# A change to a kernel

A Trainium2 kernel in raw Bass. Each change is traced through the code before it is run; then its result is given, and at the end why.

## The inputs

From the reference program:

~~~python
kernel_name = 'mk_macaron_d1_jaxref_r8_6294f9'
~~~

The reference program's inputs, by name, type and shape:

~~~text
L0_attn_u: float32 [2, 1024, 512]
L0_attn_Lambda_ri: float32 [64, 2]
L0_attn_p_ri: float32 [64, 2]
L0_attn_q_ri: float32 [64, 2]
L0_attn_Vc_ri: float32 [64, 64, 2]
L0_attn_Ct_ri: float32 [1, 64, 2]
L0_attn_Bp: float32 [64, 1]
L0_attn_D: float32 [1]
L0_attn_log_step: float32 [1]
L0_ffn_gate_q: int32 [1376, 512]
L0_ffn_gate_scale: float32 [1376]
L0_ffn_gate_A: float32 [512, 32]
L0_ffn_gate_B: float32 [32, 1376]
L0_ffn_up_q: int32 [1376, 512]
L0_ffn_up_scale: float32 [1376]
L0_ffn_up_A: float32 [512, 32]
L0_ffn_up_B: float32 [32, 1376]
L0_ffn_down_q: int32 [512, 1376]
L0_ffn_down_scale: float32 [512]
L0_ffn_down_A: float32 [1376, 32]
L0_ffn_down_B: float32 [32, 512]
~~~

## The kernel

This version passes the check below. Parts that the changes do not touch are left out, as marked.

~~~python
from contextlib import ExitStack
import concourse.bass as bass
from concourse import mybir
ALU = mybir.AluOpType
ACT = mybir.ActivationFunctionType
F32, F16, I32 = mybir.dt.float32, mybir.dt.float16, mybir.dt.int32
P = 128
Q_ZERO, Q_STEP, LR_SCALE, EPS = 7.5, 0.005, 0.02, 1e-5
Z_SCALE = 2.0 ** 11
A_SCALE = B_SCALE = 2.0 ** 8
P_SCALE = 2.0 ** 4
H_SCALE = 2.0 ** 2
CHUNKS = [(0, 2), (2, 5), (5, 8), (8, 11)]
def s4_macaron(nc, x_d, state_d, step_d, gq_d, uq_d, dq_d, scales_d, ds_d, a_d, b_d, da_d, db_d,
               omega_d, opk_d, tab_d, out_d):
    T, H = x_d.shape
    I = gq_d.shape[1]
    R = b_d.shape[0] // 4
    NS = state_d.shape[0]
    KH = H // P
    M = -(-I // P)
    LAST = I - (M - 1) * P
    SUBS = T // P
    TILES = T // 512
    TS = 4
    L = H
    rows = [P] * (M - 1) + [LAST]
    EVEN, ODD = (M + 1) // 2, M // 2
    x_v = x_d.rearrange("(s p) h -> p s h", p=P)
    out_v = out_d.rearrange("(s p) h -> p s h", p=P)
    def uses(n, m):
        return n * (EVEN if m % 2 == 0 else ODD) + m // 2
    with ExitStack() as ctx:
        def sb(name, shape, dt=F32):
# ... lines 35 to 41 stand in the diff
        DQ = (M + 1) // 2
# ... lines 43 to 51 stand in the diff
        scales = sb("scales", [P, 2, M])
        d_scale = sb("d_scale", [P, H])
# ... lines 54 to 59 stand in the diff
        veps = sb("veps", [P, TS, 1])
        rstd = sb("rstd", [P, TS, 1])
        minus_half = sb("minus_half", [P, SUBS])
        c_stats = sb("c_stats", [P, 6])
        c_meanvar = sb("c_meanvar", [P, 2])
        c_nmean = sb("c_nmean", [P, SUBS])
        c_bias = sb("c_bias", [P, SUBS])
        c_veps = sb("c_veps", [P, SUBS])
        c_rstd = sb("c_rstd", [P, SUBS])
        zs = sb("zs", [P, 2, H])
        z16 = sb("z16", [P, TS, 2, H], F16)
        p_stack = sb("p_stack", [P, 2, 2, 4, R], F16)
        ident = sb("ident", [P, P])
        ident16 = sb("ident16", [P, P], F16)
        state = sb("state", [NS, 9 + 2 * NS])
        lam, pv, lv, bp, vct = (state[:, 0:2], state[:, 2:4],
                                state[:, 4:8].rearrange("n (i c) -> n i c", i=2),
                                state[:, 8:9], state[:, 9:9 + 2 * NS].rearrange("n (c m) -> n c m", c=2))
        step_in = sb("step_in", [P, 2])
        nlam = sb("nlam", [NS, 2])
        a_step = sb("a_step", [NS, 3])
        rr = sb("rr", [NS, 2, 2])
        omega_im = sb("omega_im", [NS, L])
        w1 = sb("w1", [NS, 8])
        w2 = sb("w2", [NS, 8])
        vt = sb("vt", [NS, 2, 2])
# ... lines 86 to 89 left out
        ones = sb("ones", [1, P])
        k_max = sb("k_max", [1, 1])
        k_scale = sb("k_scale", [P, 2])
# ... lines 93 to 113 left out
        tg, tu, g32, u32, silu, h32 = parts(work, [(P, 2, 512)] * 6)
        b_raw, a_raw = parts(work, [(P, 2, I), (P, KH, 2 * R)])
        da_raw, db_raw = parts(hT, [(P, M, R), (P, H)], start=raw_at)
        den, dsq, res = parts(dq_raw, [(NS, 2, L), (NS, 2, L), (NS, 2, L)])
        tab, omega_re = parts(gq_raw, [(P, 2, KH, L), (NS, 2, L)])
        phase, ptmp, toep, dtmp, dsum, czT_low = parts(
# ... lines 120 to 122 left out
        cz16 = cz16.bitcast(F16).rearrange("p (j a h) -> p j a h", j=TS, a=2)
        czT = [t.bitcast(F16).rearrange("p (j a k t) -> p j a k t", j=TS, a=2, k=KH)
               for t in (czT_low, czT_high)]
        toep16 = toep16.bitcast(F16).rearrange("p (a m) -> p a m", a=2)
# ... lines 127 to 135 left out
        s_kin = sem("s4_inputs_loaded")
# ... lines 137 to 143 left out
        s_dcast = sem("down_cast")
# ... lines 145 to 149 left out
        s_dhi = sem("low_rank_down_hi_ready")
        s_dw = sem("low_rank_down_ready")
        s_k = sem("dve_s4_step")
        s_kp = sem("pool_s4_step")
# ... lines 154 to 159 stand in the diff
        s_phase = sem("s4_phase_ready")
        s_toep = sem("s4_toeplitz_mm")
        s_tcopy = sem("s4_toeplitz_copied")
        s_masked = sem("s4_toeplitz_masked")
        s_max = sem("s4_toeplitz_max")
        s_maxmm = sem("s4_max_everywhere")
        s_split = sem("s4_toeplitz_split")
        class Ffn:
            def __init__(self):
                def s(what):
                    return sem(f"ffn_{what}")
# ... lines 171 to 173 left out
                self.zs, self.zhi, self.z16 = s("zs"), s("z_hi"), s("z16")
                self.tp0, self.xT0 = s("first_x_transposed"), s("first_xT_ready")
                self.xT = [s(f"xT_sub{j}_ready") for j in range(4)]
# ... lines 177 to 183 stand in the diff
                self.d_mm, self.d_read = two("d_mm"), two("d_read")
                self.dl_mm, self.dsum, self.x_out = s("dl_mm"), s("dsum"), s("x_updated")
        f = Ffn()
        c_agg, c_var, c_rs, c_nb = (sem("conv_aggregated"), sem("conv_var"), sem("conv_rstd"),
                                    sem("conv_bias"))
        c_zs, c_zhi = sem("conv_zs"), sem("conv_z_hi")
        c_z16, c_z16_rest = sem("conv_first_z16"), sem("conv_other_z16")
# ... lines 191 to 197 stand in the diff
        def after(eng, semaphore, count):
            if not isinstance(count, int) or count > 0:
                eng.wait_ge(semaphore, count)
        def p_bank(n, j):
            return bank[4 + j % 3] if isinstance(n, int) and n == 0 else bank[1]
# ... lines 203 to 207 left out
        block = ctx.enter_context(nc.Block())
# ... lines 209 to 211 left out
        def _(sp):
# ... lines 213 to 224 left out
            sp.dma_start(da_raw, da_d).then_inc(s_lrd, 16)
            sp.dma_start(db_raw, db_d).then_inc(s_lrd, 16)
            sp.dma_start(d_scale[:, :], ds_d.partition_broadcast(P)).then_inc(s_lrd, 16)
            sp.dma_start(dq_raw[:, :, :],
                         dq_d[0:DQ * P, :].rearrange("(m p) h -> p m h", p=P)).then_inc(s_dq[0], 16)
            sp.dma_start(state[:, :], state_d).then_inc(s_kin, 16)
            sp.dma_start(omega_im[:, :], omega_d[2, :].partition_broadcast(NS)).then_inc(s_kin, 16)
            sp.dma_start(opk[:, :, :], opk_d).then_inc(s_kin, 16)
            sp.dma_start(X[:, 2 * TS:SUBS, :], x_v[:, 2 * TS:SUBS, :]).then_inc(s_xrest[1], 16)
            sp.wait_ge(s_dcast, DQ)
            sp.dma_start(dq_raw[:, 0:M - 1 - DQ, :],
                         dq_d[DQ * P:(M - 1) * P, :].rearrange("(m p) h -> p m h", p=P)).then_inc(s_dq[1], 16)
            sp.dma_start(dq_raw[0:LAST, M - 1 - DQ, :], dq_d[(M - 1) * P:I, :]).then_inc(s_dq[1], 16)
            sp.wait_ge(s_gcast, len(CHUNKS))
            sp.dma_start(tab, tab_d.rearrange("c (k p) m -> p c k m", p=P)).then_inc(s_tab, 16)
            sp.dma_start(omega_re, omega_d[0:2, :].partition_broadcast(NS)).then_inc(s_tab, 16)
            def transpose(n, what, j):
                cols = slice(j * P, (j + 1) * P)
                if what == "x":
                    sp.wait_ge(f.z16, n * TS + j + 1)
                    sp.sem_inc(s_released, 1)
                    sp.dma_start(xT[:, :, :, cols].rearrange("p a k t -> p (a k) t"),
                                 z16[:, j, :, :].rearrange("p a h -> p (a h)"), transpose=True)\
                        .then_inc(f.xT[j], 16)
                else:
                    sp.wait_ge(f.p_stack, n * TS + j + 1)
                    sp.sem_inc(s_released, 1)
                    sp.dma_start(PT[:, :, cols], p_stack[:, j % 2, :, :, :].rearrange("p g a r -> p (g a r)"),
                                 transpose=True).then_inc(f.PT[j % 2], 16)
            def transposes(n):
                sp.wait_ge(f.ul_mm, n * M)
# ... lines 256 to 277 left out
            with sp.Fori(0, SUBS) as s:
                sp.wait_ge(f.x_out, s + (SUBS + 1))
                sp.dma_start(out_v[:, bass.ds(s, 1), :], X[:, bass.ds(s, 1), :]).then_inc(s_out, 16)
            sp.wait_ge(s_out, 16 * SUBS)
        @block.gpsimd
        def _(pool):
            pool.memset(minus_half[:, :], -0.5).then_inc(s_const, 1)
            pool.memset(ones[:, :], 1.0).then_inc(s_const, 1)
            pool.memset(ident[:, :], 0.0).then_inc(s_const, 1)
            pool.memset(ident16[:, :], 0.0).then_inc(s_const, 1)
# ... lines 288 to 305 left out
            def link(ins):
                steps[0] += 1
                ins.then_inc(s_kp, 1)
                pool.wait_ge(s_kp, steps[0])
            def s4_norms_real():
                pool.wait_ge(s_kin, 48)
# ... lines 312 to 314 left out
                link(pool.tensor_scalar(a_step[:, 1:2], a_step[:, 0:1], 2.0, None, ALU.mult))
                link(pool.tensor_tensor(a_step[:, 2:3], nlam[:, 0:1], a_step[:, 1:2], ALU.subtract))
                pool.tensor_scalar(den[:, 0, :], omega_re[:, 0, :], a_step[:, 1:2], None, ALU.mult)
                pool.tensor_scalar(dsq[:, 0, :], omega_re[:, 1, :], nlam[:, 0:1], None, ALU.mult)
                link(pool.tensor_scalar(dsq[:, 1, :], omega_im[:, :], lam[:, 1:2], None, ALU.mult))
                link(pool.tensor_tensor(den[:, 0, :], den[:, 0, :], dsq[:, 0, :], ALU.add))
                link(pool.tensor_tensor(den[:, 0, :], den[:, 0, :], dsq[:, 1, :], ALU.add))
            def s4_norms_imag():
                pool.tensor_scalar(den[:, 1, :], omega_im[:, :], a_step[:, 2:3], None, ALU.mult)
                link(pool.tensor_scalar(dsq[:, 1, :], omega_re[:, 1, :], nlam[:, 1:2], None, ALU.mult))
                link(pool.tensor_tensor(den[:, 1, :], den[:, 1, :], dsq[:, 1, :], ALU.add))
                pool.tensor_tensor(dsq[:, 0, :], den[:, 0, :], den[:, 0, :], ALU.mult)
                link(pool.tensor_tensor(dsq[:, 1, :], den[:, 1, :], den[:, 1, :], ALU.mult))
# ... lines 328 to 332 left out
            pool.tensor_scalar(ub_w[:, :], b_raw[:, 1, :], B_SCALE, 0.0, ALU.mult, ALU.add).then_inc(s_bhi[1], 1)
            for c in range(1, len(CHUNKS)):
                cast_gate(c)
            for m in range(M):
                if m == DQ:
# ... lines 338 to 344 stand in the diff
            tile_rstds(1, range(3, TS))
            s4_norms_imag()
            with pool.Fori(2, TILES) as n:
# ... lines 348 to 355 left out
            def conv_low(i):
                b, j = i % 2, i % TS
                pool.wait_ge(c_zhi, i + 1)
                pool.tensor_tensor(cz16[:, j, 1, :], czs[:, b, :], cz16[:, j, 0, :], ALU.subtract)\
                    .then_inc(c_z16_rest, 1)
            conv_rstds(0, slice(0, SUBS - TS))
            pool.wait_ge(s_tcopy, 1)
            pool.affine_select(out=toep[:, 0:P], in_=toep[:, 0:P], compare_op=ALU.is_ge, fill=0.0, base=0,
                               pattern=[[1, P]], channel_multiplier=-1).then_inc(s_masked, 1)
            for i in range(TS, SUBS):
                conv_low(i)
                if i == 2 * TS - 1:
                    conv_rstds(1, slice(SUBS - TS, SUBS))
                if i - TS - 1 in LN_STEP:
                    q = LN_STEP[i - TS - 1]
                    ln_rstd(SUBS + q, q)
            with pool.Fori(TILES + 1, 2 * TILES) as n:
                tile_rstds(n)
        @block.scalar
        def _(act):
# ... lines 376 to 379 left out
            nc.scalar.activation(a_step[:, 0:1], step_in[0:NS, 0:1], ACT.Exp, scale=-1.0).then_inc(s_exp, 1)
            def p_high(n, j):
                act.wait_ge(f.p_mm, n * TS + j + 1)
                if isinstance(n, int) and n * TS + j < TS + 2:
                    after(act, f.p_t0, n * TS + j - 1)
                else:
                    act.wait_ge(f.PT[j % 2], (n - 1) * 32 + j // 2 * 16)
                for slot, part in ((0, 0), (3, 0), (2, 1)):
                    last = nc.scalar.activation(
                        p_stack[:, j % 2, :, slot, :],
                        p_bank(n, j)[:, part * 2 * R:(part + 1) * 2 * R].rearrange("p (g r) -> p g r", g=2),
                        ACT.Copy, scale=P_SCALE / (Z_SCALE * A_SCALE))
                last.then_inc(f.p_hi, 1)
            def p_out(j):
                act.wait_ge(f.p_t0, j + 1)
# ... lines 395 to 405 stand in the diff
                                     bank[bank_t][:, :].bitcast(F16).rearrange("p (a k t) -> p a k t", a=2, k=KH),
                                     ACT.Copy).then_inc(f.xT0, 1)
            def scaled(out, in_, g, m):
                return nc.scalar.activation(out, in_, ACT.Copy, scale=scales[0:rows[m], g, m:m + 1])
            def h_high(n, m):
                b, r = m % 2, rows[m]
                act.wait_ge(f.h[b], uses(n, m) + 1)
                nc.scalar.activation(hT[0:r, m, 0, :], h32[0:r, b, :], ACT.Copy, scale=H_SCALE)\
                    .then_inc(f.hhi[b], 1)
            def tile(n, more, s4=False):
                for m in range(M):
                    b, r, k = m % 2, rows[m], uses(n, m)
                    act.wait_ge(f.g_mm, n * M + m + 1)
                    after(act, f.g[b], k)
                    scaled(tg[0:r, b, :], bank[0][0:r, :], 0, m).then_inc(f.tg[b], 1)
                    if m:
                        h_high(n, m - 1)
                    act.wait_ge(f.u_mm, n * M + m + 1)
                    after(act, f.u[b], k)
                    scaled(tu[0:r, b, :], bank[1][0:r, :], 1, m).then_inc(f.tu[b], 1)
                    act.wait_ge(f.g[b], k + 1)
                    after(act, f.h[b], k)
                    nc.scalar.activation(silu[0:r, b, :], g32[0:r, b, :], ACT.Silu).then_inc(f.silu[b], 1)
# ... lines 429 to 441 stand in the diff
                b, j = i % 2, i % TS
                act.wait_ge(c_nb, 1 + i // (SUBS - TS))
                if i >= 2:
                    wait_z16(act, i - 2)
                nc.scalar.activation(czs[:, b, :], X[:, i, :], ACT.Identity, bias=c_bias[:, i:i + 1],
                                     scale=c_rstd[:, i:i + 1]).then_inc(c_zs, 1)
                act.wait_ge(c_zs, i + 1)
                if i >= TS:
                    before = i - TS
                    act.wait_ge(c_zT[before % (2 * TS)], before // (2 * TS) * 16 + 16)
                nc.scalar.activation(cz16[:, j, 0, :], czs[:, b, :], ACT.Copy).then_inc(c_zhi, 1)
            def cast_up(c):
                act.wait_ge(s_q[c], 32)
                cols = slice(CHUNKS[c][0] * P, min(CHUNKS[c][1] * P, I))
                nc.scalar.activation(uw[:, :, cols], uq_raw[:, :, cols], ACT.Copy, bias=-Q_ZERO)\
# ... lines 457 to 461 left out
            nc.scalar.activation(gb_w[:, :], b_raw[:, 0, :], ACT.Copy, scale=B_SCALE).then_inc(s_bhi[0], 1)
# ... lines 463 to 484 left out
            with act.Fori(TILES + 1, 2 * TILES - 1) as n:
                tile(n, True)
            tile(2 * TILES - 1, False)
        @block.vector
        def _(dve):
# ... lines 490 to 497 left out
            def ln_apply(n, j, s):
                b, k = j % 2, n * TS + j
                after(dve, f.z16, k - 1)
                dve.wait_ge(f.rstd, k + 1)
                V.tensor_scalar(zs[:, b, :], at(s), meanvar[:, j, 0:1], rstd[:, j, :],
                                ALU.subtract, ALU.mult).then_inc(f.zs, 1)
                dve.wait_ge(f.zs, k + 1)
                if isinstance(n, int) and n == 1:
                    dve.wait_ge(f.tp0, j + 1)
                else:
                    after(dve, f.xT[j], (n - 1) * 16)
                V.tensor_copy(z16[:, j, 0, :], zs[:, b, :]).then_inc(f.zhi, 1)
                dve.wait_ge(f.zhi, k + 1)
                V.tensor_tensor(z16[:, j, 1, :], zs[:, b, :], z16[:, j, 0, :], ALU.subtract)\
                    .then_inc(f.z16, 1)
            def p_split(n, j):
                dve.wait_ge(f.p_hi, n * TS + j + 1)
                V.scalar_tensor_tensor(p_stack[:, j % 2, :, 1, :],
# ... lines 516 to 525 stand in the diff
                V.scalar_tensor_tensor(hT[0:r, m, 1, :], h32[0:r, b, :], H_SCALE, hT[0:r, m, 0, :],
                                       ALU.mult, ALU.subtract).then_inc(f.hlo[b], 1)
            def down_read(n, j):
# ... lines 529 to 535 stand in the diff
                s = k - base * TS
# ... lines 537 to 543 stand in the diff
                if base == 0:
                    dve.drain()
                    V.bn_stats(c_stats[:, :], at(s))
                    dve.drain()
                    V.bn_aggr(c_meanvar[:, :], c_stats[:, :]).then_inc(c_agg, 1)
                    dve.wait_ge(c_agg, s + 1)
                    V.tensor_scalar(c_nmean[:, bass.ds(s, 1)], c_meanvar[:, 0:1], -1.0, None, ALU.mult)
                    V.tensor_scalar(c_veps[:, bass.ds(s, 1)], c_meanvar[:, 1:2], EPS, 1.0 / Z_SCALE ** 2,
                                    ALU.add, ALU.mult).then_inc(c_var, 1)
            def tile(n, base, more, s4=False):
                c = LR_SCALE / (P_SCALE * B_SCALE)
                k0 = (n + 1) * TS
                x0 = k0 - base * TS
                for m in range(M):
                    b, r, k = m % 2, rows[m], uses(n, m)
                    dve.wait_ge(f.tg[b], k + 1)
                    dve.wait_ge(f.gl_mm, n * M + m + 1)
                    after(dve, f.silu[b], k)
                    V.scalar_tensor_tensor(g32[0:r, b, :], bank[2][0:r, :], c, tg[0:r, b, :],
# ... lines 563 to 565 left out
                    if isinstance(n, int) and n == 0 and m == 1:
                        dve.wait_ge(s_xrest[0], 16)
                    if isinstance(n, int) and n == 0 and m == 2:
                        down_b()
                    if isinstance(n, int) and n == 0 and m == 4:
                        down_a()
                    dve.wait_ge(f.tu[b], k + 1)
                    dve.wait_ge(f.ul_mm, n * M + m + 1)
                    after(dve, f.h[b], k)
                    V.scalar_tensor_tensor(u32[0:r, b, :], bank[3][0:r, :], c, tu[0:r, b, :],
# ... lines 576 to 578 left out
                    after(dve, f.hlo[b], k)
                    V.tensor_tensor(h32[0:r, b, :], silu[0:r, b, :], u32[0:r, b, :], ALU.mult)\
                        .then_inc(f.h[b], 1)
                    if more and m in (1, 3, 6, 8):
                        j = (1, 3, 6, 8).index(m)
                        ln_stats(k0 + j, j, x0 + j)
                    if more and m in (5, 7):
                        j = (5, 7).index(m)
                        ln_apply(n + 1, j, x0 + j)
                    if s4:
# ... lines 589 to 595 left out
                            s4_roots()
                        if m in (6, 8):
                            s4_phase(m - 6, m - 4)
                h_low(n, M - 1)
# ... lines 600 to 617 stand in the diff
                    for i in range(TS):
                        conv_low(i)
                        if i == 1:
                            s4_split()
                if isinstance(n, int) and n == 0:
# ... lines 623 to 628 stand in the diff
                dve.wait_ge(s_lr, 16)
                V.tensor_scalar(a_w[:, :, 0:2 * R], a_raw, A_SCALE, None, ALU.mult).then_inc(s_ahi, 1)
                dve.wait_ge(s_ahi, 1)
                V.scalar_tensor_tensor(a_w[:, :, 2 * R:4 * R], a_raw, A_SCALE, a_w[:, :, 0:2 * R],
                                       ALU.mult, ALU.subtract).then_inc(s_aw, 1)
            def low_rank_b(g):
                w, last = (gb_w, ub_w)[g], slice(3 * R, 4 * R)
                dve.wait_ge(s_bhi[g], 1)
                V.scalar_tensor_tensor(w[last, :], b_raw[last, g, :], B_SCALE, w[last, :],
                                       ALU.mult, ALU.subtract).then_inc(s_bw, 1)
            def down_b():
                dve.wait_ge(s_lrd, 48)
                last = slice(3 * R, 4 * R)
                V.tensor_scalar(d_scale[:, :], d_scale[:, :], 0.5 * Q_STEP / H_SCALE, None, ALU.mult)
                V.tensor_scalar(db_w[:, :], db_raw, B_SCALE, None, ALU.mult).then_inc(s_dhi, 1)
                dve.wait_ge(s_dhi, 1)
# ... lines 645 to 655 stand in the diff
                steps[0] += 1
                ins.then_inc(s_k, 1)
                dve.wait_ge(s_k, steps[0])
# ... lines 659 to 665 stand in the diff
                    V.tensor_scalar(vt[:, 0, :], rr[:, 1, :], li, None, ALU.mult)
                    link(V.tensor_scalar(vt[:, 1, :], rr[:, 0, :], li, None, ALU.mult))
                    V.scalar_tensor_tensor(w1[:, 2 * i:2 * i + 2], rr[:, 0, :], lr, vt[:, 0, :],
                                           ALU.mult, ALU.add)
                    link(V.scalar_tensor_tensor(w1[:, 4 + 2 * i:6 + 2 * i], rr[:, 1, :], lr, vt[:, 1, :],
                                                ALU.mult, ALU.subtract))
                V.tensor_scalar(w2[:, 0:4], w1[:, 4:8], -1.0, None, ALU.mult)
                V.tensor_copy(w2[:, 4:8], w1[:, 0:4])
            def s4_inverse(half):
                dve.wait_ge(s_den, 1)
                cols = slice(half * L // 2, (half + 1) * L // 2)
# ... lines 677 to 682 left out
            def product(o, ar, ai, br, bi):
# ... lines 684 to 686 left out
                link(V.tensor_tensor(cw[:, 15, :], ai, br, ALU.mult))
                V.tensor_tensor(cw[:, o, :], cw[:, 12, :], cw[:, 13, :], ALU.subtract)
                link(V.tensor_tensor(cw[:, o + 1, :], cw[:, 14, :], cw[:, 15, :], ALU.add))
            def s4_sums():
                dve.wait_ge(s_cauchy, 1)
                link(V.tensor_copy(cs[:, :, :], bank[5][:, 0:8 * KH].rearrange("p (k c) -> p k c", c=8)))
# ... lines 693 to 695 left out
                link(V.tensor_scalar(cw[:, 4, :], cw[:, 4, :], 1.0, None, ALU.add))
            def s4_roots():
                V.tensor_tensor(cw[:, 6, :], cw[:, 4, :], cw[:, 4, :], ALU.mult)
                link(V.tensor_tensor(cw[:, 7, :], cw[:, 5, :], cw[:, 5, :], ALU.mult))
                link(V.tensor_tensor(cw[:, 6, :], cw[:, 6, :], cw[:, 7, :], ALU.add))
                link(V.reciprocal(cw[:, 7, :], cw[:, 6, :]))
                V.tensor_tensor(cw[:, 8, :], cw[:, 4, :], cw[:, 7, :], ALU.mult)
                link(V.scalar_tensor_tensor(cw[:, 9, :], cw[:, 5, :], -1.0, cw[:, 7, :],
                                            ALU.mult, ALU.mult))
                product(10, cw[:, 2, :], cw[:, 3, :], cw[:, 8, :], cw[:, 9, :])
                V.tensor_tensor(cw[:, 0, :], cs[:, :, 0], cw[:, 10, :], ALU.subtract)
                link(V.tensor_tensor(cw[:, 1, :], cs[:, :, 4], cw[:, 11, :], ALU.subtract))
                link(V.tensor_scalar(cw[:, 2:4, :], cw[:, 0:2, :], 2.0 / (L * Z_SCALE), None, ALU.mult))
            def s4_phase(k0, k1):
                dve.wait_ge(s_tab, 32)
                for k in range(k0, k1):
                    at_r, at_i = cw[:, 2, k:k + 1], cw[:, 3, k:k + 1]
                    cos, sin = tab[:, 0, k, 0:P], tab[:, 1, k, 0:P]
                    V.tensor_scalar(ptmp[:, 0, :], sin, at_i, None, ALU.mult)
                    link(V.tensor_scalar(ptmp[:, 1, :], cos, at_i, None, ALU.mult))
                    V.scalar_tensor_tensor(phase[:, 0, k, :], cos, at_r, ptmp[:, 0, :], ALU.mult, ALU.add)
                    link(V.scalar_tensor_tensor(phase[:, 1, k, :], sin, at_r, ptmp[:, 1, :],
                                                ALU.mult, ALU.subtract))
# ... lines 719 to 721 left out
            def s4_diagonal():
# ... lines 723 to 725 left out
                V.scalar_tensor_tensor(toep[:, 0:P], ident[:, :], d_col[:, :], toep[:, 0:P],
                                       ALU.mult, ALU.add).then_inc(s_masked, 1)
            def s4_maximum():
                dve.wait_ge(s_masked, 2)
                V.tensor_reduce(k_max[:, :], toep[0:1, :], mybir.AxisListType.X, ALU.max,
# ... lines 731 to 737 stand in the diff
                V.tensor_tensor(toep16[:, 1, :], toep[:, :], toep16[:, 0, :], ALU.subtract).then_inc(s_split, 1)
            def conv_low(i):
                b, j = i % 2, i % TS
                dve.wait_ge(c_zhi, i + 1)
                V.tensor_tensor(cz16[:, j, 1, :], czs[:, b, :], cz16[:, j, 0, :], ALU.subtract)\
                    .then_inc(c_z16, 1)
            def conv_add(i):
                j = i % TS
                dve.wait_ge(c_mm[j], i // TS + 1)
                V.scalar_tensor_tensor(X[:, i, :], c_bank[j][:, :], k_scale[:, 0:1], X[:, i, :],
                                       ALU.mult, ALU.add).then_inc(c_out[j], 1)
# ... lines 749 to 755 left out
            p_split(0, 0)
            low_rank_b(0)
            p_split(0, 1)
# ... lines 759 to 761 left out
            p_split(0, 2)
            p_split(0, 3)
# ... lines 764 to 766 left out
            with dve.Fori(1, TILES - 1) as n:
                tile(n, 0, True)
            tile(TILES - 1, 0, False, s4=True)
            for i in range(SUBS):
                if i in LN_STEP:
                    q = LN_STEP[i]
                    dve.wait_ge(c_out[q], 1)
# ... lines 774 to 779 left out
            for j in range(TS):
                dve.wait_ge(c_out[j], SUBS // TS)
            tile(TILES, TILES, True)
            with dve.Fori(TILES + 1, 2 * TILES - 1) as n:
                tile(n, TILES, True)
            tile(2 * TILES - 1, TILES, False)
        @block.tensor
        def _(pe):
            mm = nc.tensor.matmul
            def x_transpose(j, k, bank_t):
                pe.wait_ge(f.z16, k + 1)
                after(pe, f.xT0, k - 1)
                dst = bank[bank_t][:, :].bitcast(F16).rearrange("p (a k t) -> p a k t", a=2, k=KH)
                for a in range(2):
                    for c in range(KH):
                        last = nc.tensor.transpose(dst[:, a, c, :], z16[:, j, a, c * P:(c + 1) * P],
                                                   ident16[:, :])
                last.then_inc(f.tp0, 1)
            def p_product(n, j):
                if isinstance(n, int) and n == 0:
                    pe.wait_ge(f.xT0, j + 1)
                else:
                    pe.wait_ge(f.xT[j], n * 16)
                if not (isinstance(n, int) and n == 0 and j < 3):
                    pe.wait_ge(f.p_stack, j - 2 if isinstance(n, int) and n == 0 else n * TS + j)
                for c in range(KH):
                    for a in range(2):
                        last = mm(p_bank(n, j)[:, 0:4 * R], xT[:, a, c, j * P:(j + 1) * P], a_w[:, c, :],
                                  start=(c == 0 and a == 0), stop=(c == KH - 1 and a == 1))
                last.then_inc(f.p_mm, 1)
            def p_transpose(j):
                pe.wait_ge(f.p_stack, j + 1)
                after(pe, f.PT0, j)
                for g in range(2):
# ... lines 814 to 851 stand in the diff
                    before = uses(n, m - 1) + 1 if m else n * EVEN
                    cols = slice(m * P, m * P + r)
                    def product(g):
                        w, dst, done = ((gw, bank[0], f.g_mm), (uw, bank[1], f.u_mm))[g]
# ... lines 856 to 861 stand in the diff
                            for a in range(2):
                                last = mm(dst[0:r, :], w[:, c, cols], xT[:, a, c, :],
                                          start=(c == 0 and a == 0), stop=(c == KH - 1 and a == 1))
                        last.then_inc(done, 1)
                    def low_rank(g):
                        w, dst, done = ((gb_w, bank[2], f.gl_mm), (ub_w, bank[3], f.ul_mm))[g]
                        after(pe, (f.g, f.u)[g][pb], before)
                        if m == 0 and g == 0:
                            if isinstance(n, int) and n == 0:
                                pe.wait_ge(f.PT0, TS)
                            else:
                                for b in range(2):
# ... lines 874 to 882 stand in the diff
                    if not started:
                        product(0)
                    if not late:
# ... lines 886 to 889 left out
                        low_rank(0)
                    low_rank(1)
                    if s4 and m == 2:
# ... lines 893 to 929 stand in the diff
                    last = mm(bank[5][:, cols], res[:, 1, k * P:(k + 1) * P], w2[:, :], start=False, stop=True)
                last.then_inc(s_cauchy, 1)
            def toeplitz(n):
# ... lines 933 to 950 stand in the diff
                        last = mm(c_bank[j][:, c * P:L], czT[i // TS % 2][:, j, a, c, :],
                                  toep16[:, t, 0:L - c * P],
                                  start=(c == 0 and a == 0 and t == 0), stop=(c == KH - 1 and t == 1))
                last.then_inc(c_mm[j], 1)
            pe.wait_ge(s_ident, 2)
            def first_products(j):
                pe.wait_ge(f.xT0, j + 1)
                cols = slice(j * P, (j + 1) * P)
                for g, w in enumerate((gw, uw)):
                    pe.wait_ge((s_gcast, s_ucast)[g], 1)
                    for c in range(KH):
                        for a in range(2):
                            last = mm(bank[g][:, cols], w[:, c, 0:P], xT[:, a, c, cols],
                                      start=(c == 0 and a == 0), stop=(c == KH - 1 and a == 1))
                    if j == TS - 1:
                        last.then_inc((f.g_mm, f.u_mm)[g], 1)
# ... lines 967 to 973 left out
            p_product(0, 0)
            p_product(0, 1)
            p_transpose(0)
            first_products(2)
            p_product(0, 2)
            p_transpose(1)
            p_product(0, 3)
# ... lines 981 to 997 left out
def kernel(**inputs):
# ... lines 999 to 1003 left out
    H = a["L0_attn_u"].shape[-1]
    I = a["L0_ffn_gate_q"].shape[0]
    M = -(-I // P)
# ... lines 1007 to 1021 left out
    tab = _np.stack([_np.cos(angle), _np.sin(angle)]).astype(_np.float32)
# ... lines 1023 to 1046 left out
~~~

## The check

Each version is built for the chip and then run in the instruction-level simulator with its race detector on. The run must end, and the outputs must be finite and agree with the reference within bounds. A version can fail by a data race, a semaphore race, a deadlock, NaN or inf, wrong values, a read of memory that it has not written, or a refusal by the build. The simulator fills memory that was never written with NaN and refuses most reads of bytes that still belong to an earlier tile.

## Change 1, to the kernel above

~~~diff
--- before.py
+++ after.py
@@ -35,7 +35,9 @@
             return ctx.enter_context(nc.sbuf_tensor(name, shape, dt))
         def sem(name):
             return ctx.enter_context(nc.semaphore(name))
-        bank = [ctx.enter_context(nc.psum_tensor(f"bank{i}", [P, 512], F32)) for i in range(8)]
+        bank = [ctx.enter_context(nc.psum_tensor(f"bank{i}", [P, 512], F32)) for i in range(4)]
+        down_acc = [ctx.enter_context(nc.psum_tensor(f"down_acc{b}", [P, 2, 512], F32)) for b in range(2)]
+        bank += [down_acc[b][:, h, :] for b in range(2) for h in range(2)]
         X = sb("X", [P, SUBS, H])
         gq_raw = sb("gq_raw", [P, KH, I], I32)
         uq_raw = sb("uq_raw", [P, KH, I], I32)
@@ -43,9 +45,10 @@
         dq_raw = sb("dq_raw", [P, DQ, H], I32)
         gw = sb("gw", [P, KH, I], F16)
         uw = sb("uw", [P, KH, I], F16)
-        dw = sb("dw", [P, M, H], F16)
+        HH = H // 2
+        HALF = HH + 2 * R
+        dw = sb("dw", [P, M, 2, HALF], F16)
         a_w = sb("a_w", [P, KH, 4 * R], F16)
-        da_w = sb("da_w", [P, M, 4, R], F16)
         gb_w = sb("gb_w", [P, I], F16)
         ub_w = sb("ub_w", [P, I], F16)
         db_w = sb("db_w", [P, H], F16)
@@ -54,6 +57,7 @@
         xT = sb("xT", [P, 2, KH, 512], F16)
         PT = sb("PT", [P, 2, 512], F16)
         PdT = sb("PdT", [P, 512], F16)
+        pd_stack = sb("pd_stack", [P, 2, 4, R], F16)
         hT = sb("hT", [P, M, 2, 512], F16)
         stats = sb("stats", [P, 6])
         meanvar = sb("meanvar", [P, TS, 2])
@@ -154,6 +158,7 @@
         s_den = sem("s4_norms_ready")
         s_inverse = sem("s4_inverses_ready")
         s_bmm = sem("s4_b_mm")
+        s_bread = sem("s4_b_copied")
         s_exp = sem("s4_step_exp")
         s_res = sem("s4_resolvents_ready")
         s_cauchy = sem("s4_cauchy_mm")
@@ -177,7 +182,8 @@
                 self.p_mm, self.p_hi, self.p_stack = s("p_mm"), s("p_hi"), s("p_stack")
                 self.p_t0, self.PT0 = s("first_p_transposed"), s("first_PT_ready")
                 self.PT = two("PT_ready")
-                self.pd_mm, self.pd_hi, self.pd_out = s("pd_mm"), s("pd_hi"), s("pd_ready")
+                self.pd_mm, self.pd_hi, self.pd_stack = s("pd_mm"), s("pd_hi"), s("pd_stack")
+                self.pd_t, self.pd_out = s("pd_transposed"), s("PdT_ready")
                 self.g_mm, self.gl_mm, self.u_mm, self.ul_mm = s("g_mm"), s("gl_mm"), s("u_mm"), s("ul_mm")
                 self.tg, self.tu, self.g, self.u = two("tg"), two("tu"), two("g"), two("u")
                 self.silu, self.h, self.hhi, self.hlo = two("silu"), two("h"), two("hhi"), two("hlo")
@@ -191,7 +197,7 @@
         c_zT = [sem(f"conv_zT_{j}_ready") for j in range(2 * TS)]
         c_mm = [sem(f"conv_mm_{j}") for j in range(TS)]
         c_out = [sem(f"conv_out_{j}") for j in range(TS)]
-        c_bank = [bank[4], bank[5], bank[2], bank[3]]
+        c_bank = bank[4:8]
         AHEAD = TS + 2
         LN_STEP = {TS - 1 + 2 * q: q for q in range(TS)}
         P_STEP = {2 * TS + 2 * q: q for q in range(TS)}
@@ -338,7 +344,8 @@
                     tile_rstds(1, range(0, 2))
                 if m in (0, DQ):
                     pool.wait_ge(s_dq[m // DQ], 16 if m == 0 else 32)
-                pool.tensor_scalar(dw[0:rows[m], m, :], dq_raw[0:rows[m], m % DQ, :], -Q_ZERO, 1.0,
+                pool.tensor_scalar(dw[0:rows[m], m, :, 0:HH],
+                                   dq_raw[0:rows[m], m % DQ, :].rearrange("p (c h) -> p c h", c=2), -Q_ZERO, 1.0,
                                    ALU.add, ALU.mult).then_inc(s_dcast, 1)
             tile_rstds(1, range(2, 3))
             s4_norms_real()
@@ -395,11 +402,19 @@
                 nc.scalar.activation(PT[:, :, j * P:(j + 1) * P],
                                      bank[7][:, 0:P].bitcast(F16).rearrange("p (a t) -> p a t", a=2),
                                      ACT.Copy).then_inc(f.PT0, 1)
-            def pd_high(n):
-                act.wait_ge(f.pd_mm, n + 1)
-                after(act, f.dl_mm, n * TS)
-                nc.scalar.activation(PdT[:, :], bank[0][:, :], ACT.Copy,
-                                     scale=1.0 / (H_SCALE * A_SCALE)).then_inc(f.pd_hi, 1)
+            def pd_high(n, j):
+                k = n * TS + j
+                act.wait_ge(f.pd_mm, k + 1)
+                after(act, f.pd_t, k - 1)
+                for slot, col in ((0, 0), (3, 0), (2, R)):
+                    last = nc.scalar.activation(pd_stack[:, j % 2, slot, :], down_acc[j % 2][:, 0, HH + col:HH + col + R],
+                                                ACT.Copy, scale=1.0 / (H_SCALE * A_SCALE))
+                last.then_inc(f.pd_hi, 1)
+            def pd_copy(n, j):
+                act.wait_ge(f.pd_t, n * TS + j + 1)
+                after(act, f.dl_mm, n * TS + j)
+                nc.scalar.activation(PdT[:, j * P:(j + 1) * P], bank[3][:, 0:P // 2].bitcast(F16), ACT.Copy)\
+                    .then_inc(f.pd_out, 1)
             def x_out(j, k, bank_t):
                 act.wait_ge(f.tp0, k + 1)
                 nc.scalar.activation(xT[:, :, :, j * P:(j + 1) * P],
@@ -429,13 +444,15 @@
                     if isinstance(n, int) and n == 0 and m in (0, 2, 4):
                         cast_up(1 + m // 2)
                 h_high(n, M - 1)
-                pd_high(n)
-                if more:
-                    for j in range(TS):
+                for j in range(TS):
+                    pd_high(n, j)
+                    pd_copy(n, j)
+                    if more:
                         p_high(n + 1, j)
+                    if s4 and j == 1:
+                        act.wait_ge(s_toep, 1)
+                        nc.scalar.activation(toep[:, :], bank[0][:, :], ACT.Copy).then_inc(s_tcopy, 1)
                 if s4:
-                    act.wait_ge(s_toep, 1)
-                    nc.scalar.activation(toep[:, :], bank[2][:, :], ACT.Copy).then_inc(s_tcopy, 1)
                     for i in range(AHEAD):
                         conv_norm(i)
             def conv_norm(i):
@@ -516,10 +533,11 @@
                                        p_bank(n, j)[:, 0:2 * R].rearrange("p (g r) -> p g r", g=2),
                                        P_SCALE / (Z_SCALE * A_SCALE), p_stack[:, j % 2, :, 0, :],
                                        ALU.mult, ALU.subtract).then_inc(f.p_stack, 1)
-            def pd_split(n):
-                dve.wait_ge(f.pd_hi, n + 1)
-                V.scalar_tensor_tensor(PdT[R:2 * R, :], bank[0][R:2 * R, :], 1.0 / (H_SCALE * A_SCALE),
-                                       PdT[R:2 * R, :], ALU.mult, ALU.subtract).then_inc(f.pd_out, 1)
+            def pd_split(n, j):
+                dve.wait_ge(f.pd_hi, n * TS + j + 1)
+                V.scalar_tensor_tensor(pd_stack[:, j % 2, 1, :], down_acc[j % 2][:, 0, HH:HH + R],
+                                       1.0 / (H_SCALE * A_SCALE), pd_stack[:, j % 2, 0, :],
+                                       ALU.mult, ALU.subtract).then_inc(f.pd_stack, 1)
             def h_low(n, m):
                 b, r = m % 2, rows[m]
                 dve.wait_ge(f.hhi[b], uses(n, m) + 1)
@@ -529,7 +547,8 @@
                 b, k = j % 2, n * TS + j
                 dve.wait_ge(f.d_mm[b], n * 2 + j // 2 + 1)
                 after(dve, f.dsum, k - 1)
-                V.tensor_tensor(dtmp[:, b, :], bank[4 + b][:, :], d_scale[:, :], ALU.mult)\
+                V.tensor_tensor(dtmp[:, b, :].rearrange("p (c h) -> p c h", c=2), down_acc[b][:, :, 0:HH],
+                                d_scale[:, :].rearrange("p (c h) -> p c h", c=2), ALU.mult)\
                     .then_inc(f.d_read[b], 1)
             def down_add(n, j, base):
                 b, k = j % 2, n * TS + j
@@ -537,7 +556,7 @@
                 dve.wait_ge(f.dl_mm, k + 1)
                 after(dve, f.x_out, k)
                 dve.wait_ge(f.d_read[b], n * 2 + j // 2 + 1)
-                V.scalar_tensor_tensor(dsum[:, :], bank[6][:, :], 0.5 * LR_SCALE / B_SCALE,
+                V.scalar_tensor_tensor(dsum[:, :], bank[2][:, :], 0.5 * LR_SCALE / B_SCALE,
                                        dtmp[:, b, :], ALU.mult, ALU.add).then_inc(f.dsum, 1)
                 dve.wait_ge(f.dsum, k + 1)
                 V.tensor_tensor(at(s), at(s), dsum[:, :], ALU.add).then_inc(f.x_out, 1)
@@ -600,18 +619,12 @@
                 if more:
                     for j in (2, 3):
                         ln_apply(n + 1, j, x0 + j)
-                pd_split(n)
-                if more:
-                    p_split(n + 1, 0)
-                    p_split(n + 1, 1)
-                down_read(n, 0)
-                if more:
-                    p_split(n + 1, 2)
-                down_add(n, 0, base)
-                if more:
-                    p_split(n + 1, 3)
-                down_read(n, 1)
-                down_add(n, 1, base)
+                for j in (0, 1):
+                    pd_split(n, j)
+                    if more:
+                        p_split(n + 1, j)
+                    down_read(n, j)
+                    down_add(n, j, base)
                 if s4:
                     s4_diagonal()
                     s4_maximum()
@@ -623,6 +636,9 @@
                     s4_vectors()
                     s4_inverse(0)
                 for j in (2, 3):
+                    pd_split(n, j)
+                    if more:
+                        p_split(n + 1, j)
                     down_read(n, j)
                     down_add(n, j, base)
             def low_rank_a():
@@ -645,11 +661,9 @@
                 V.scalar_tensor_tensor(db_w[last, :], db_raw[last, :], B_SCALE, db_w[last, :],
                                        ALU.mult, ALU.subtract)
             def down_a():
-                for slot in (0, 1, 3):
-                    hi = V.tensor_scalar(da_w[:, :, slot, :], da_raw, A_SCALE, None, ALU.mult)
-                hi.then_inc(s_dhi, 1)
+                V.tensor_scalar(dw[:, :, 0, HH:HH + R], da_raw, A_SCALE, None, ALU.mult).then_inc(s_dhi, 1)
                 dve.wait_ge(s_dhi, 2)
-                V.scalar_tensor_tensor(da_w[:, :, 2, :], da_raw, A_SCALE, da_w[:, :, 0, :],
+                V.scalar_tensor_tensor(dw[:, :, 0, HH + R:HALF], da_raw, A_SCALE, dw[:, :, 0, HH:HH + R],
                                        ALU.mult, ALU.subtract).then_inc(s_dw, 1)
             steps = [0]
             def link(ins):
@@ -659,7 +673,7 @@
             def s4_vectors():
                 dve.wait_ge(s_kin, 48)
                 dve.wait_ge(s_bmm, 1)
-                V.tensor_copy(rr[:, :, 0], bank[7][0:NS, 0:2])
+                V.tensor_copy(rr[:, :, 0], bank[0][0:NS, 0:2]).then_inc(s_bread, 1)
                 link(V.tensor_copy(rr[:, :, 1], pv))
                 for i in range(2):
                     lr, li = lv[:, i, 0:1], lv[:, i, 1:2]
@@ -731,7 +745,7 @@
                                 apply_absolute_value=True).then_inc(s_max, 1)
             def s4_split():
                 dve.wait_ge(s_maxmm, 1)
-                link(V.tensor_scalar(k_scale[:, 0:1], bank[3][:, 0:1], 1e-30, 2.0 ** -13, ALU.max, ALU.mult))
+                link(V.tensor_scalar(k_scale[:, 0:1], bank[1][:, 0:1], 1e-30, 2.0 ** -13, ALU.max, ALU.mult))
                 link(V.reciprocal(k_scale[:, 1:2], k_scale[:, 0:1]))
                 link(V.tensor_scalar(toep[:, :], toep[:, :], k_scale[:, 1:2], None, ALU.mult))
                 link(V.tensor_copy(toep16[:, 0, :], toep[:, :]))
@@ -814,38 +828,37 @@
                     last = nc.tensor.transpose(bank[7][:, g * P // 2:(g + 1) * P // 2].bitcast(F16),
                                                p_stack[:, j % 2, g, :, :].rearrange("p a r -> p (a r)"), ident16[:, :])
                 last.then_inc(f.p_t0, 1)
-            def pd_product(n, half):
-                if half == 0:
-                    pe.wait_ge(f.tg[(M - 1) % 2], uses(n, M - 1) + 1)
-                    pe.wait_ge(f.hlo[0], uses(n, M - 3) + 1)
-                    pe.wait_ge(f.hlo[1], uses(n, M - 4) + 1)
-                for m in (range(0, DQ), range(DQ, M))[half]:
-                    if m >= M - 2:
-                        pe.wait_ge(f.hlo[m % 2], uses(n, m) + 1)
+            def h_ready(n, m):
+                if m in (0, 1):
+                    pe.wait_ge(f.hlo[m], uses(n, M - 3 - m) + 1)
+                if m >= M - 2:
+                    pe.wait_ge(f.hlo[m % 2], uses(n, m) + 1)
+            def down_pass(n, j, c, blocks):
+                b, width = j % 2, (HALF, HH)[c]
+                if c == 0 and blocks[0] == 0:
+                    after(pe, f.d_read[b], n * 2 + j // 2)
+                for m in blocks:
+                    if j == 0 and c == 0:
+                        h_ready(n, m)
+                        if isinstance(n, int) and n == 0:
+                            pe.wait_ge(s_dcast, m + 1)
                     for a in range(2):
-                        last = mm(bank[0][:, :], da_w[0:rows[m], m, :, :].rearrange("p a r -> p (a r)"),
-                                  hT[0:rows[m], m, a, :], start=(m == 0 and a == 0),
+                        last = mm(down_acc[b][:, c, 0:width], hT[0:rows[m], m, a, j * P:(j + 1) * P],
+                                  dw[0:rows[m], m, c, 0:width], start=(m == 0 and a == 0),
                                   stop=(m == M - 1 and a == 1))
-                if half:
-                    last.then_inc(f.pd_mm, 1)
+                if blocks[-1] == M - 1:
+                    last.then_inc((f.pd_mm, f.d_mm[b])[c], 1)
+            def pd_transpose(n, j):
+                pe.wait_ge(f.pd_stack, n * TS + j + 1)
+                after(pe, f.pd_out, n * TS + j)
+                nc.tensor.transpose(bank[3][:, 0:P // 2].bitcast(F16),
+                                    pd_stack[:, j % 2, :, :].rearrange("p a r -> p (a r)"), ident16[:, :])\
+                    .then_inc(f.pd_t, 1)
             def down_low(n, j):
-                pe.wait_ge(f.pd_out, n + 1)
+                pe.wait_ge(f.pd_out, n * TS + j + 1)
                 after(pe, f.dsum, n * TS + j)
-                mm(bank[6][:, :], PdT[:, j * P:(j + 1) * P], db_w[:, :], start=True, stop=True)\
+                mm(bank[2][:, :], PdT[:, j * P:(j + 1) * P], db_w[:, :], start=True, stop=True)\
                     .then_inc(f.dl_mm, 1)
-            def down_half(n, j, half):
-                b = j % 2
-                if half == 0:
-                    after(pe, f.d_read[b], n * 2 + j // 2)
-                for m in (range(0, DQ), range(DQ, M))[half]:
-                    if j == 0 and isinstance(n, int) and n == 0:
-                        pe.wait_ge(s_dcast, m + 1)
-                    for a in range(2):
-                        last = mm(bank[4 + b][:, :], hT[0:rows[m], m, a, j * P:(j + 1) * P],
-                                  dw[0:rows[m], m, :], start=(m == 0 and a == 0),
-                                  stop=(m == M - 1 and a == 1))
-                if half:
-                    last.then_inc(f.d_mm[b], 1)
             def tile(n, more, s4=False, first=False):
                 for m in range(M):
                     r, pb = rows[m], (m - 1) % 2 if m else (M - 1) % 2
@@ -856,6 +869,8 @@
                         after(pe, (f.tg, f.tu)[g][pb], before)
                         if m == 0 and g == 1:
                             pe.wait_ge(f.p_stack, n * TS + TS)
+                        if m == 0 and g == 0 and not (isinstance(n, int) and n == 0):
+                            pe.wait_ge(s_bread, 1)
                         if isinstance(n, int) and n == 0:
                             pe.wait_ge((s_gcast, s_ucast)[g], 1 + sum(m >= m1 for _, m1 in CHUNKS))
                         for c in range(KH):
@@ -874,9 +889,8 @@
                                     pe.wait_ge(f.PT[b], n * 32)
                         if isinstance(n, int) and n == 0 and m == 0:
                             pe.wait_ge(s_bw, g + 1)
-                        if first and m == 0 and n != 0:
-                            for out_read in c_out:
-                                pe.wait_ge(out_read, SUBS // TS)
+                        if m == 0 and g == 0:
+                            after(pe, f.dsum, n * TS)
                         mm(dst[0:r, :], w[:, cols], PT[:, g, :], start=True, stop=True).then_inc(done, 1)
                     late = first and m == 0
                     started = late and n == 0
@@ -893,37 +907,32 @@
                         cauchy(n)
                 if isinstance(n, int) and n == 0:
                     pe.wait_ge(s_dw, 1)
-                    pe.wait_ge(s_kin, 48)
-                    for c in range(2):
-                        last = mm(bank[7][0:NS, c:c + 1], vct[:, c, :], bp, start=True, stop=True)
-                    last.then_inc(s_bmm, 1)
-                pd_product(n, 0)
-                pd_product(n, 1)
-                if more:
-                    p_product(n + 1, 0)
-                down_half(n, 0, 0)
-                if more:
-                    p_product(n + 1, 1)
-                down_half(n, 0, 1)
-                down_low(n, 0)
-                down_half(n, 1, 0)
-                if more:
-                    p_product(n + 1, 2)
-                if s4:
-                    toeplitz(n)
-                down_half(n, 1, 1)
-                down_low(n, 1)
-                if more:
-                    p_product(n + 1, 3)
-                for j in (2, 3):
-                    down_half(n, j, 0)
-                    down_half(n, j, 1)
+                if first and n != 0:
+                    for out_read in c_out:
+                        pe.wait_ge(out_read, SUBS // TS)
+                EARLY = range(0, M - 2)
+                LATE = range(M - 2, M)
+                for j in range(TS):
+                    down_pass(n, j, 0, EARLY)
+                    down_pass(n, j, 0, LATE)
+                    if more:
+                        p_product(n + 1, j)
+                    if j == 0 and isinstance(n, int) and n == 0:
+                        pe.wait_ge(s_kin, 48)
+                        for c in range(2):
+                            last = mm(bank[0][0:NS, c:c + 1], vct[:, c, :], bp, start=True, stop=True)
+                        last.then_inc(s_bmm, 1)
+                    if s4 and j == 1:
+                        toeplitz(n)
+                    down_pass(n, j, 1, EARLY)
+                    pd_transpose(n, j)
+                    down_pass(n, j, 1, LATE)
                     down_low(n, j)
                     if s4 and j == 2:
                         toeplitz_max()
             def cauchy(n):
                 pe.wait_ge(s_res, 1)
-                pe.wait_ge(f.d_read[1], n * 2)
+                pe.wait_ge(f.d_read[0], n * 2)
                 for k in range(KH):
                     cols = slice(8 * k, 8 * k + 8)
                     mm(bank[5][:, cols], res[:, 0, k * P:(k + 1) * P], w1[:, :], start=True, stop=False)
@@ -933,18 +942,18 @@
                 pe.wait_ge(s_phase, 1)
                 for k in range(KH):
                     for c in range(2):
-                        last = mm(bank[2][:, :], phase[:, c, k, :], tab[:, c, k, :],
+                        last = mm(bank[0][:, :], phase[:, c, k, :], tab[:, c, k, :],
                                   start=(k == 0 and c == 0), stop=(k == KH - 1 and c == 1))
                 last.then_inc(s_toep, 1)
             def toeplitz_max():
                 pe.wait_ge(s_const, 4)
                 pe.wait_ge(s_max, 1)
-                mm(bank[3][:, 0:1], ones[:, :], k_max[:, :], start=True, stop=True).then_inc(s_maxmm, 1)
+                mm(bank[1][:, 0:1], ones[:, :], k_max[:, :], start=True, stop=True).then_inc(s_maxmm, 1)
             def conv_product(i):
                 j = i % TS
                 pe.wait_ge(c_zT[i % (2 * TS)], i // (2 * TS) * 16 + 16)
-                if i < 2:
-                    pe.wait_ge(f.d_read[i], 2 * TILES)
+                if i < TS:
+                    pe.wait_ge(f.d_read[i // 2], 2 * TILES)
                 after(pe, c_out[j], i // TS)
                 for c in range(KH):
                     for a, t in (0, 0), (1, 0), (0, 1):
~~~

### Trace

1. Diff in order.
- PSUM: four single banks plus `down_acc[0..1]` of [P,2,512]; banks 4, 5 are acc0 and banks 6, 7 are acc1.
- SBUF: `dw` becomes [P,M,2,HALF], `da_w` goes, `pd_stack` is added.
- Semaphores: `s_bread`, `pd_stack`, `pd_t` are added; `pd_out` moves to ACT.
- `c_bank` is banks 4 to 7.
- The Pool cast writes `dw[..., 0:HH]`.
- ACT: `pd_high(n, j)` and `pd_copy(n, j)` run per j; the Toeplitz copy from bank 0 comes after j == 1.
- DVE: `pd_split(n, j)` runs per j, two before the S4 block and two after; `down_read` takes two half banks; `down_add` reads bank 2.
- `down_a` writes into `dw`; `s4_vectors` reads bank 0; `s4_split` reads bank 1.
- PE: `down_pass`, `pd_transpose`, `down_low` into bank 2; S4 products go to banks 0 and 1; waits in `product`, `low_rank`, `cauchy` and `conv_product` change.

2. Shapes. The transposed x fills one bank with 2 × KH × 128 fp16, so KH = 4 and H = 512; four stacked slots of R fill 128 rows, so R = 32. HH = 256 and HALF = 320, which is below the 512 fp32 of one bank. PSUM is 4 + 2·2 = 8 banks. With M = 11 (CHUNKS end at 11), `dw` grows by 11·(640−512)·2 = 2816 B and `da_w` frees 11·128·2 = 2816 B; `pd_stack` adds 512 B. Growth is small and the total cannot be formed.

3. Does the stacking keep the arithmetic? Slots 0 and 3 get the high part, slot 1 gets `down_acc - pd_stack slot 0`, slot 2 gets the columns at HH+R, which hold the low part of da. That is the previous layout hi, residual, low-weight, hi, against `db_w` whose last R rows are the low part. The transpose gives 128 fp16 columns in 64 fp32 words of bank 3, an even contiguous run, as the Trainium skill's PSUM page requires for 2-byte transposes. The values agree.

4. Are the blocks of hT ready? `h_ready(n, 0)` waits `hlo[0]` for `uses(n, 8)+1`, covering even blocks to 8; `h_ready(n, 1)` waits `uses(n, 7)+1` on `hlo[1]`, covering odd blocks to 7; blocks 9 and 10 have their own waits. All are reached in c == 0 at j == 0, before c == 1. The removed wait on `f.tg` for block 10 is implied by `hlo` of block 10: h needs silu, which needs g, which needs tg. So banks 0 to 3 are free after LATE.

5. Does an accumulator get overwritten before it is read? `down_pass(n, 2, 0)` waits `d_read[0] >= 2n+1`, the read of j = 0; `down_read` follows `pd_split` on DVE, which follows `pd_hi`. For pass j = 0 of the next tile the wait is 2(n+1), two reads. Both halves are covered because c == 1 follows c == 0. ACT and DVE read bank 4 while PE writes bank 5, different banks, so no collision there.

6. `cauchy` uses bank 5, now in acc0, and its wait became `d_read[0] >= 2n`. DVE copies it in `s4_sums` within the m loop, before `h_low(n, M - 1)`; PE reaches bank 5 again only after that `hlo`. Ordered.

7. Bank 0 at n = 0: the B product is read by `s4_vectors`, which raises `s_bread`; `product(0)` at m = 0 of tile 1 waits it. Bank 2: `low_rank(0)` waits `f.dsum >= n*TS`. Bank 3: `down_low` had waited `pd_out` for the last transpose. `pd_stack` has two slots and `pd_high` at k waits `pd_t >= k-1`, the transpose of k−2. These stay ordered.

8. Do the three queues interleave in an ordinary tile, n = 0? PE: c0(0), `p_product(1,0)`, B product, c1 EARLY, `pd_transpose(0,0)` waiting pd_stack 1. ACT: `pd_high(0,0)`, then `pd_copy(0,0)` waiting pd_t 1. DVE: `pd_split(0,0)` gives pd_stack 1. The transpose runs, the copy gives pd_out 1, `down_low` runs. `p_high(1,0)` then feeds `p_split(1,0)`, then `down_read` and `down_add`. For j = 1 the same, then DVE runs `s4_vectors`, whose `s_bmm` is already issued. Then j = 2 and 3. Progress is made. A middle tile has the same order without the B part.

9. What of the last tile of the first FFN, `tile(TILES - 1, 0, False, s4=True)`? Let n = TILES−1 and k0 = n·TS. The j = 0 round passes as above. At j = 1 PE does c0, `toeplitz(n)` into bank 0, c1 and the transpose; ACT does `pd_high`, `pd_copy`, then waits `s_toep`, which PE issued earlier, and copies. DVE does `pd_split(n,1)`, `down_read`, `down_add`, then `s4_diagonal` and `s4_maximum`. Pool masks after `s_tcopy`. Nothing blocks so far.

10. What does DVE do next? Straight after `s4_maximum()` the unchanged lines of the same `if s4:` run:
`for i in range(TS): conv_low(i)` with `if i == 1: s4_split()`.
Only afterwards comes `for j in (2, 3): pd_split(n, j)`. `conv_low(0)` starts with `dve.wait_ge(c_zhi, i + 1)`, so c_zhi must be 1.

11. Who raises `c_zhi`? Only ACT's `conv_norm`, called as `for i in range(AHEAD): conv_norm(i)` after the complete loop `for j in range(TS): pd_high(n, j); pd_copy(n, j)`. So ACT must pass `pd_copy(n, 2)`, which waits `f.pd_t >= k0+3`. That increment comes from PE's `pd_transpose(n, 2)`, which first does `pe.wait_ge(f.pd_stack, n * TS + j + 1)`, that is k0+3. At this point pd_stack is k0+2. The third increment is in `pd_split(n, 2)` on DVE, behind `conv_low(0)`.

12. The cycle: DVE `conv_low(0)` waits ACT `conv_norm(0)`; ACT is at `pd_copy(n,2)` waiting PE; PE is at `pd_transpose(n,2)` waiting DVE. Could another producer raise `f.pd_stack`? No other line increments it. A second cycle stands behind the first: `s4_split` waits `s_maxmm`, raised by `toeplitz_max()` after `down_low(n, 2)`, which needs pd_out k0+3 and hence the same `pd_split(n, 2)`. In the old code one `pd_split(n)` preceded this block, so PE and ACT needed no further pd work from DVE.

13. Remaining places, briefly. `conv_product` waits `d_read[i // 2] >= 2*TILES` for i < 4, matching banks 4, 5 for acc0 and 6, 7 for acc1. `c_out` waits now precede the second FFN's first down pass, the first writer of those banks there. No fault is seen in either.

14. Weighing: operands look legal, and the ordering of steps 4 to 7 holds up to the S4 tile. The circular wait in the S4 tile depends on no timing; queues are in program order and all three engines stop. The forecast is a deadlock in tile TILES−1, with DVE at `conv_low(0)`, ACT at `pd_copy(n, 2)` and PE at `pd_transpose(n, 2)`.

Verdict before the run: it deadlocks (chance of passing: 3 in 100).

### Result

The version deadlocked.

~~~text
DeadlockException: Deadlock detected!
simulate(): machine quiescent with 22 timeline(s) still parked — deadlock:
  core 0 I-1072: parked on SemWait { wait: SyncWait { sync_type: semaphore, id: 173, ant_name: Some("ffn_pd_transposed"), wait_mode: sem_ge_imm, wait_value: Some(15), wait_reg: None }, receive_overhead_ns: 4 }
  core 0 I-126: parked on SemWait { wait: SyncWait { sync_type: semaphore, id: 208, ant_name: Some("conv_first_z16"), wait_mode: sem_ge_imm, wait_value: Some(1), wait_reg: None }, receive_overhead_ns: 0 }
  core 0 I-2884: parked on SemWait { wait: SyncWait { sync_type: semaphore, id: 207, ant_name: Some("conv_z_hi"), wait_mode: sem_ge_imm, wait_value: Some(1), wait_reg: None }, receive_overhead_ns: 7 }
  core 0 I-378: parked on SemWait { wait: SyncWait { sync_type: semaphore, id: 207, ant_name: Some("conv_z_hi"), wait_mode: sem_ge_imm, wait_value: Some(5), wait_reg: None }, receive_overhead_ns: 35 }
[cut]
~~~

## Trying a fix

Steps 10 to 12 found this cycle. With TS = 4 and n = 3, `ffn_pd_transposed` at 15 is ACT's `pd_copy(3, 2)`, and `conv_z_hi` at 1 is DVE's `conv_low(0)`. ACT finishes both remaining rounds before `conv_norm(0)`, so both `pd_split` calls must precede `conv_low(0)`. The printed message is cut.

~~~diff
--- before.py
+++ after.py
@@ -629,4 +629,6 @@
                     s4_diagonal()
                     s4_maximum()
+                    for j in (2, 3):
+                        pd_split(n, j)
                     for i in range(TS):
                         conv_low(i)
@@ -637,5 +639,6 @@
                     s4_inverse(0)
                 for j in (2, 3):
-                    pd_split(n, j)
+                    if not s4:
+                        pd_split(n, j)
                     if more:
                         p_split(n + 1, j)
~~~

After `s4_maximum`, PE can pass `toeplitz_max` and reach the j = 3 pass, whose `d_read[1]` wait is already met. Both splits and `pd_copy` calls then finish without `down_add(n, 2)`, which only `down_low(n, 3)` needs, so `conv_norm(0)` runs. The two `pd_stack` slots keep their order and counts. The remaining risk is a hidden fault in the convolution's new banks 4 to 7 or in left-out lines. Chance of passing: 80 in 100.

The patched version passed the check.

The run confirms that the wait cycle is gone in the simulator; the patched version was not run on a chip. It cures the fault and keeps every handshake per j. The patch makes DVE wait for PE's j = 3 first pass before `conv_low(0)`, but ACT's `conv_norm(0)` already stood behind `pd_copy(n, 3)`, so `conv_low(0)` could not have passed its wait earlier. The hunks were not tested apart. The forecast's "which only `down_low(n, 3)` needs" is too strong: DVE's `down_read(n, 3)` stands behind `down_add(n, 2)`, and `low_rank(0)` counts `f.dsum` too.

## Why change 1 failed

The deciding rule comes from the code: each engine meets its waits in its own program order, so an increment queued behind a wait cannot help to meet that wait. Before the change, the one `pd_split(n)` stood ahead of the `conv_low` block and served all four sub-tiles. A chip would hang too; the Trainium skill's page "Debugging Trainium Hangs" names an unsatisfiable set of semaphore waits as a cause (not run).

The trace in hindsight. The forecast was right, and steps 10 to 12 decided it.

Step 6 rests on left-out lines: the call of `s4_sums` is not printed, though the later `s4_roots()` is. Step 13 leans on calls with `first` that are not printed.

Step 12's second cycle, `s4_split` against `toeplitz_max()`, follows from the printed order, but the failing run stopped before it. In the patched version `pd_split(n, 2)` precedes `s4_split`, so that cycle is gone as well. The failing result settles the wait cycle: its printed lines show the waits of ACT and DVE, and PE's wait at `pd_transpose(n, 2)` follows from the code. The bank order of steps 5 to 7 is borne out by the patched version's simulator run.

To carry over. When one handshake per tile becomes one per sub-tile, list for each engine the unchanged blocks that stand between the new rounds, and check that each wait in them can be met before the later rounds run.
